# A change to a kernel

A Trainium2 kernel in raw Bass. Each change is traced through the code before it is run; then its result is given, and at the end why.

## The inputs

From the reference program:

~~~python
kernel_name = 'mk_gnn_preln_d4_gnn_r8_8488b8'
~~~

The reference program's inputs, by name, type and shape:

~~~text
x: float32 [6250, 128]
src: int32 [106250]
dst: int32 [106250]
edge_type_8: int32 [106250]
L0_gnn_Wl1: float32 [128, 128]
L0_gnn_bl1: float32 [128]
L0_gnn_Wr1: float32 [128, 128]
L0_gnn_gamma: float32 [128]
L0_gnn_beta: float32 [128]
L0_gnn_Wl2: float32 [128, 128]
L0_gnn_bl2: float32 [128]
L0_gnn_Wr2: float32 [128, 128]
L1_gnn_bases: float32 [2, 4, 128, 128]
L1_gnn_comp: float32 [2, 9, 4]
L1_gnn_root: float32 [2, 128, 128]
L1_gnn_bias: float32 [2, 128]
L2_gnn_W1: float32 [128, 128]
L2_gnn_b1: float32 [128]
L2_gnn_W2: float32 [128, 128]
L2_gnn_b2: float32 [128]
L2_gnn_gamma: float32 [128]
L2_gnn_beta: float32 [128]
L3_gnn_node_anchor: float32 [5, 128]
L3_gnn_attn_w: float32 [5, 128]
L3_gnn_attn_b: float32 [5]
L3_gnn_edge_anchor: float32 [5, 128]
L3_gnn_edge_w: float32 [5, 256]
L3_gnn_edge_b: float32 [5]
~~~

## The kernel

This version passes the check below. Parts that the changes do not touch are left out, as marked.

~~~python
import concourse.bass as bass
from concourse import mybir
from concourse.alu_op_type import AluOpType as ALU
from contextlib import ExitStack
FP = mybir.dt.float32
I32 = mybir.dt.int32
BF = mybir.dt.bfloat16
ACT = mybir.ActivationFunctionType
AX = mybir.AxisListType
P = 128
N = 6250
E = 106250
NB = 50
# ... lines 14 to 23 left out
R = 8
# ... lines 25 to 29 left out
AW = P + R
# ... lines 31 to 36 left out
NORM_DVE = 30
UB = 5
UW = UB * 2 * A5
def gnn_stack(nc, x, src, dst, edge_type, Wl1, bl1, Wr1, gamma0, beta0, Wl2, bl2, Wr2,
# ... lines 41 to 43 left out
    with ctx:
        def sb(name, cols, dt=FP, parts=P):
            return ctx.enter_context(nc.sbuf_tensor(name, [parts, cols], dt))
# ... lines 47 to 57 left out
        H = sb("H", NB * P)
        O = sb("O", NB * P)
        T = sb("T", NB * P)
        A = sb("A", NB * AW)
        blocks = lambda t: t[:, 0:NB * P].rearrange("p (b f) -> p b f", f=P)
        by_feature = lambda t: t[:, 0:NB * P].rearrange("p (b f) -> p f b", f=P)
        X3, H3, O3, T3 = blocks(X), blocks(H), blocks(O), blocks(T)
        A3 = A[:, :].rearrange("p (b f) -> p b f", f=AW)
        AF = A3[:, :, 0:P]
        inv_deg = sb("inv_deg", NB)
        inv_cnt = sb("inv_cnt", NB * R)
        digits = sb("digits", NB * PARTS * R, BF)
        digits4 = digits[:, :].rearrange("p (b t r) -> p b t r", t=PARTS, r=R)
        src_i = sb("src_i", COLS, I32)
        xw_i = sb("xw_i", COLS, I32)
        et_f = sb("et_f", COLS)
# ... lines 74 to 83 left out
        outside = sb("outside", GT)
# ... lines 85 to 89 left out
        G = [sb(f"G{g}", GT * AW) for g in range(4)]
        G3 = [t[:, :].rearrange("p (j f) -> p j f", f=AW) for t in G]
        S = sb("S", 2 * GT * 2 * P)
        S3 = [S[:, i * GT * 2 * P:(i + 1) * GT * 2 * P].rearrange("p (j d) -> p j d", d=2 * P) for i in range(2)]
        dst_b = [sb(f"dst_b{i}", GT * P, I32) for i in range(2)]
        iota = sb("iota", 2 * P)
        iota_p = sb("iota_p", 1)
        ident = sb("ident", P)
        ones = sb("ones", P)
        row_mask = sb("row_mask", 1)
        WT = sb("WT", 4 * P)
        PRJ = sb("PRJ", P)
        Wcat = [sb(f"Wcat{l}", (R + 1) * P) for l in range(2)]
        W1s, W2s = sb("W1s", P), sb("W2s", P)
        rows = sb("rows", 9 * P)
        BL1, GA0, BE0, BL2, B10, B11, B2, GA2, BE2 = (rows[:, i * P:(i + 1) * P] for i in range(9))
# ... lines 106 to 114 stand in the diff
        var = sb("var", P)
        sd = sb("sd", P)
        part = sb("part", P)
        raw_i = [O[:, a * COLS:(a + 1) * COLS].bitcast(I32) for a in range(3)]
        raw3 = [r.rearrange("t (c p) -> t c p", p=P) for r in raw_i]
        raw_f = [O[:, (3 + a) * COLS:(4 + a) * COLS] for a in range(3)]
        blk_t = T[:, 0:COLS].bitcast(I32)
        blk_f = T[:, COLS:2 * COLS]
        tile_lo, tile_hi = T[:, 2 * COLS:2 * COLS + 8], T[:, 2 * COLS + 8:2 * COLS + 16]
        diag = T[:, 2 * COLS + P:2 * COLS + P + 14 * P].rearrange("p (c t) -> p c t", t=P)
# ... lines 125 to 132 left out
        row_stats = T[:, 0:NB * 6]
# ... lines 134 to 166 left out
        bank = [psum[:, i * 512:(i + 1) * 512] for i in range(8)]
# ... lines 168 to 193 left out
        digits_ready = sem("digits_ready")
        mixed = sem("mixed")
# ... lines 196 to 216 left out
        staged_d = sem("staged_d")
        staged_a = sem("staged_a")
        transposed = sem("transposed")
        t_copied = sem("t_copied")
        multiplied = sem("multiplied")
        evac_d = sem("evac_d")
        evac_a = sem("evac_a")
        hidden = sem("hidden")
        hidden_c = sem("hidden_c")
# ... lines 226 to 244 left out
        rest_table_in = sem("rest_table_in")
        rest_staged = sem("rest_staged")
        rest_gathered = [sem(f"rest_gathered{z}") for z in range(7)]
        rest_step = [sem(f"rest_step{z}") for z in range(7)]
# ... lines 249 to 258 left out
        SAGE1, SAGE2, HOP1, HOP2, GIN, PROJ, ANCHOR = range(7)
        BY_DVE, BY_ACT = (SAGE1, SAGE2, GIN, PROJ), (SAGE1, SAGE2, HOP1, HOP2, ANCHOR)
# ... lines 261 to 275 stand in the diff
        class Chain:
            def __init__(self, eng, sem):
                self.eng, self.sem, self.n = eng, sem, 0
            def __call__(self, ins):
                self.n += 1
# ... lines 281 to 287 stand in the diff
            return eng.If(eng.value_load(rest_i[0:1, 0:1], min_val=0, max_val=1) > 0)
        @block.sync
        def _(sp):
# ... lines 291 to 312 left out
            for to, of in loads:
                sp.dma_start(to, of).then_inc(weights_in, 16)
            sp.wait_ge(edges_in, 9 * 16)
            sp.dma_start(dst_rows.rearrange("(c t p) -> t c p", p=P, c=CHUNKS), raw3[1]).then_inc(dst_out, 16)
            def group_destinations(q, groups):
                with sp.Fori(0, groups // 2) as it:
                    for s in range(2):
# ... lines 320 to 322 left out
                        sp.dma_start(dst_b[s][:, :], dst_rows[bass.ds(edge, GT * P)].partition_broadcast(P)).then_inc(dst_in[s], 16)
            def store_h(first, last):
                in_table = h_table.rearrange("(b p) f -> p b f", p=P)
                sp.dma_start(in_table[:, first:last, :], H3[:, first:last, :]).then_inc(table_in, 16)
            def store_normed(v, norm, first):
                sp.wait_ge(h_first, first)
# ... lines 329 to 331 left out
                sp.wait_ge(h_act, NORM_ACT_STEPS * norm)
                store_h(NORM_DVE, NB)
# ... lines 334 to 339 left out
            sp.wait_ge(mixed, MIX_STEPS + 1)
            group_destinations(0, GROUPS)
            sp.wait_ge(prep_done, 1)
            with if_rest(sp):
                sp.wait_ge(rest_table, 1)
                sp.dma_start(cnt_table.rearrange("(b p) r -> p b r", p=P),
                             inv_cnt[:, :].rearrange("p (b r) -> p b r", r=R)).then_inc(rest_table_in, 16)
            for l in range(2):
                with sp.Fori(0, NB // 2) as it:
# ... lines 349 to 355 stand in the diff
                                     xw_out[s].rearrange("p (r f) -> p r f", f=P)).then_inc(xw_stored[s], 16)
# ... lines 357 to 360 left out
            for j in range(UB):
# ... lines 362 to 364 left out
            group_destinations(1, GROUPS + 4)
# ... lines 366 to 375 stand in the diff
        @block.gpsimd
        def _(pool):
# ... lines 378 to 381 left out
            def gather(to, table, idx, done):
                nc.gpsimd.indirect_dma_start(out=to, out_offset=None, in_=table,
# ... lines 384 to 391 left out
            def gather_rest(z, *tables):
                with if_rest(pool):
                    if z in (REST_WT, REST_L3):
                        pool.wait_ge(rest_table_in, 16 if z == REST_WT else 32)
# ... lines 396 to 401 left out
            def mix_weights():
                then = Chain(pool, mixed)
                pool.wait_ge(weights_in, 16 * WEIGHT_LOADS)
                for l in range(2):
# ... lines 406 to 415 left out
                    nc.gpsimd.tensor_tensor(relation(R), relation(R), root_s[:, l, :], ALU.add).then_inc(mixed, 1)
# ... lines 417 to 446 left out
        def _(act):
            def sqrt(to, of, v):
                act.wait_ge(to_root, v)
                nc.scalar.activation(to, of, ACT.Sqrt).then_inc(rooted, 1)
            def stage_pass(q, idx, more=None):
                with act.Fori(0, ITERS) as it:
                    for g in range(4):
                        act.wait_ge(windows_summed, GROUPS * q + it * 4 + g + 1)
                        nc.scalar.activation(stage[g][:, :], idx[:, bass.ds((it * 4 + g) * GT, GT)],
                                             ACT.Copy).then_inc(idx_staged, 1)
                        if more:
                            more(it, g)
            def one_hot_rows(q, it, g, to, used, used_at, meanwhile=None):
# ... lines 460 to 462 left out
                nc.scalar.activation(to[0], dst_b[g % 2][:, :], ACT.Abs, bias=neg_row[0][:, bass.ds(k, 1)])
                nc.scalar.activation(to[1], dst_b[g % 2][:, :], ACT.Abs, bias=neg_row[1][:, bass.ds(k, 1)]).then_inc(oht_abs, 1)
# ... lines 465 to 467 left out
                nc.scalar.activation(to[0], to[0], ACT.Relu, bias=1.0, scale=-1.0)
                nc.scalar.activation(to[1], to[1], ACT.Relu, bias=1.0, scale=-1.0).then_inc(oht_ready, 1)
            def block_loop(i, stage_block=None, late=None):
                w = width_in(i)
# ... lines 472 to 478 stand in the diff
                    if stage_block and not is_block(b, steps - 1):
                        act.wait_ge(transposed, n + 2)
                        stage_block(b + 1, 1 - s).then_inc(staged_a, 1)
                    act.wait_ge(transposed, n + 3)
                    if i != GIN:
                        act.wait_ge(multiplied, n + 1)
                    elif not is_block(b, 0, 1):
                        act.wait_ge(hidden, b - 1)
                    cols = P if i == ANCHOR else w
                    nc.scalar.activation(tT[s][0:parts, 0:cols], bank[6 + s][0:parts, 0:cols], ACT.Copy).then_inc(t_copied, 1)
                    if late and not is_block(b, 0):
# ... lines 490 to 496 stand in the diff
                    for j in range(5):
                        b = it * 5 + NORM_DVE + j
                        last = nc.scalar.activation(H[:, bass.ds(b * P, P)], X[:, bass.ds(b * P, P)], ACT.Relu,
                                                    bias=neg_mean[:, bass.ds(b, 1)], scale=stat2[:, bass.ds(b, 1)])
                    last.then_inc(h_act, 1)
            def squares(norm):
                for half in range(2):
# ... lines 504 to 511 stand in the diff
                act.wait_ge(edges_t, c + 1)
                to = (src_f, dst_f, et_f)[c // 2]
                w = 4 * P if c % 2 == 0 else 3 * P
                nc.scalar.activation(to[:, (c % 2) * 4 * P:(c % 2) * 4 * P + w], bank[c % 2][:, 0:w], ACT.Copy).then_inc(edges_c, 1)
            act.wait_ge(w_t, 1)
            nc.scalar.activation(WT[:, :], bank[2][:, :], ACT.Copy).then_inc(w_c, 1)
            nc.scalar.activation(PRJ[:, :], bank[3][:, 0:P], ACT.Copy).then_inc(w_c, 1)
            sqrt(stat2[:, :], stat[:, :], 1)
            normalise(1)
# ... lines 521 to 545 stand in the diff
            act.wait_ge(h_ready, 5)
# ... lines 547 to 554 stand in the diff
            sqrt(stat2[:, :], stat[:, :], 8)
            normalise(4)
            act.wait_ge(h_ready, 6)
            block_loop(PROJ)
            act.wait_ge(soft_in, 1)
            nc.scalar.activation(n5[0], n5[0], ACT.Exp).then_inc(soft_exp, 1)
            def stage_16(it, u):
                act.wait_ge(logits_done, it + 1)
                nc.scalar.activation(stage16[u][:, :], src_i[:, bass.ds(it * L16, L16)], ACT.Copy).then_inc(idx16, 1)
            def rows_ahead(it, u, g):
                lo = lo_l3[u][:, g * GT:(g + 1) * GT, :]
                def source_distances():
                    act.wait_ge(scattered, 4 if isinstance(it, int) else it * 4 + g - 3)
                    for j in range(GT):
                        last = nc.scalar.activation(lo[:, j, :], iota[:, 0:P], ACT.Abs,
                                                    bias=neg_lo[:, bass.ds(it * L16 + g * GT + j, 1)])
# ... lines 571 to 573 left out
                if g < 2:
                    act.wait_ge(lo_abs, it * 2 + g + 1)
                    nc.scalar.activation(lo, lo, ACT.Relu, bias=1.0, scale=-1.0).then_inc(lo_ready, 1)
# ... lines 577 to 597 left out
        def _(pe):
            pe.sem_inc(transposed, 2)
            pe.sem_inc(multiplied, 2)
# ... lines 601 to 624 left out
            nc.tensor.transpose(bank[3][:, 0:P], w_raw[:, 4, :], ident[:, :]).then_inc(w_t, 1)
# ... lines 626 to 664 left out
                last.then_inc(looked_up, 1)
            def block_loop(i, products, first=None):
# ... lines 667 to 695 stand in the diff
                    early(NB - 1, 1)
                for m in range(steps_of(i) - lag, steps_of(i)):
# ... lines 698 to 705 stand in the diff
                    if not (isinstance(m, int) and m < 2):
                        pe.wait_ge(evac_a, NB * l + m - 1)
                    nc.tensor.matmul(bank[2 + 2 * s][:, :], tT[s][:, 0:P], Wcat[l][:, 0:4 * P], start=True, stop=True)
                    nc.tensor.matmul(bank[3 + 2 * s][:, :], tT[s][:, 0:P], Wcat[l][:, 4 * P:8 * P], start=True, stop=True)
                    return nc.tensor.matmul(bank[s][:, 0:P], tT[s][:, 0:P], Wcat[l][:, 8 * P:9 * P], start=True, stop=True)
                return products
# ... lines 712 to 721 stand in the diff
            pe.wait_ge(prep_done, 1)
            sum_pass(0, AW)
            rest_pass(REST_SAGE1, AW)
            block_loop(SAGE1, sage(0, 1))
            node_sums(1)
            node_sums(2)
            pe.wait_ge(digits_ready, 1)
            sum_pass(1, P, look_up_counts)
            rest_pass(REST_SAGE2, P)
            block_loop(SAGE2, sage(2, 3))
            pe.wait_ge(mixed, MIX_STEPS + 1)
            for l in range(2):
                block_loop(HOP1 + l, hop(l))
                sum_pass(2 + l, P)
                rest_pass(REST_HOP1 + l, P)
            sum_pass(4, P)
            rest_pass(REST_GIN, P)
# ... lines 739 to 745 stand in the diff
                    for j in range(GT):
                        t = g * GT + j
# ... lines 748 to 805 left out
            pe.wait_ge(anchors_in, 16 * 2 * UB)
            block_loop(ANCHOR, anchor_sums)
        @block.vector
        def _(dve):
            V = nc.vector
            ch = Chain(dve, dve_done)
            over = lambda t, a, b: t.unsqueeze(2).broadcast_to([P, a, b])
# ... lines 813 to 826 left out
            dve.sem_inc(evac_d, 2)
# ... lines 828 to 837 left out
            V.tensor_scalar(ident[:, :], iota[:, 0:P], iota_p[:, :], None, ALU.is_equal).then_inc(ident_done, 1)
# ... lines 839 to 848 left out
            for i, t in enumerate((tile_lo, tile_hi)):
                for c in range(CHUNKS):
                    V.tensor_scalar(diag[:, i * CHUNKS + c, :], ident[:, :], t[:, c:c + 1], None, ALU.mult).then_inc(ranges_d, 1)
# ... lines 852 to 895 left out
            def wait_for_normed(v):
                dve.wait_ge(h_ready, v)
                dve.wait_ge(h_act, NORM_ACT_STEPS * normed[0])
            norms = [0]
            def batch_norm(gamma, beta):
# ... lines 901 to 903 left out
                halves = [slice(0, NB // 2), slice(NB // 2, NB)]
                over_blocks = lambda t: t.unsqueeze(1).broadcast_to([P, NB // 2, P])
# ... lines 906 to 911 stand in the diff
                for half, to in enumerate((part, var)):
                    dve.wait_ge(squared, 2 * norms[0] + half + 1)
                    last = V.reduce_sum(to[:, :], H3[:, halves[half], :].rearrange("p b f -> p f b"), AX.X)
# ... lines 915 to 918 left out
                ch(V.reciprocal(sd[:, :], sd[:, :]))
                ch(V.tensor_tensor(sd[:, :], sd[:, :], gamma, ALU.mult))
                scale = lambda at: V.tensor_tensor(T3[:, at, :], T3[:, at, :], over_blocks(sd[:, :]), ALU.mult)
                return halves, scale, over_blocks(beta)
            def sum_pass(q, weights=None, more=None, beside=()):
                cols = AW if q == 0 else P
# ... lines 925 to 937 left out
                V.memset(A[:, :], 0.0).then_inc(sums_added, 1)
                windows(0, 0, 0)
                def iteration(it, beside):
                    at = [dve.value_load(blk_i[0:1, bass.ds(it * 4 + g, 1)], min_val=0, max_val=NB - 2) for g in range(4)]
                    for g in range(4):
# ... lines 943 to 946 left out
                        to = A[:, bass.ds(at[g] * AW, 2 * AW)].rearrange("p (h f) -> p h f", f=AW)[:, :, 0:cols]
# ... lines 948 to 959 left out
            class Steps:
                def __init__(self, sem, k, steps):
                    self.sem, self.at, self.n, self.steps = sem, k * steps, 0, steps
                def __call__(self, ins):
                    self.n += 1
                    assert self.n <= self.steps
                    ins.then_inc(self.sem, 1)
                    dve.wait_ge(self.sem, self.at + self.n)
# ... lines 968 to 973 left out
            def rest_window(z, k, w, to, sums, weights=None, columns=None):
# ... lines 975 to 983 left out
                if to is not None:
                    V.tensor_tensor(to, to, sums, ALU.add).then_inc(rest_added, 1)
                    dve.wait_ge(rest_added, n)
                V.tensor_scalar(rest4[:, :], rest4[:, :], 2.0 * P, None, ALU.subtract).then_inc(rest_shift, 1)
                dve.wait_ge(rest_shift, n)
            def rest_pass(z, idx, cols, weights=None):
                with if_rest(dve):
                    with dve.Fori(0, GROUPS) as k:
# ... lines 992 to 994 left out
                        if cols == AW:
                            then(V.tensor_tensor(G3[0][:, :, P:AW], iota[:, 0:R].unsqueeze(1).broadcast_to([P, GT, R]),
                                                 over(et_f[:, bass.ds(k * GT, GT)], GT, R), ALU.is_equal))
# ... lines 998 to 1000 left out
                        with dve.Fori(0, WINDOWS) as w:
                            pair = lambda t: t.rearrange("p (h f) -> p h f", f=AW)[:, :, 0:cols]
                            rest_window(z, k, w, pair(A[:, bass.ds(w * 2 * AW, 2 * AW)]), pair(bank[0][:, 0:2 * AW]), weights, S3[0])
            def rest_weights():
                with if_rest(dve):
                    V.memset(rest_w[:, :], 0.0).then_inc(rest_table, 1)
                    dve.wait_ge(rest_table, 1)
                    with dve.Fori(0, GROUPS) as k:
                        then = Steps(rest_step[REST_WT], k, 11)
                        take_rest(then, k)
                        then(V.tensor_scalar(rest4[:, :], rest4[:, :], 0.0, None, ALU.max))
                        V.tensor_copy(stage[0][:, :], rest4[:, :]).then_inc(rest_staged, 1)
                        then(V.tensor_tensor(ohe[0], iota[:, 0:R].unsqueeze(1).broadcast_to([P, GT, R]),
                                             over(et_f[:, bass.ds(k * GT, GT)], GT, R), ALU.is_equal))
                        dve.wait_ge(rest_gathered[REST_WT], 16 * GT * (k + 1))
                        then(V.tensor_tensor(rest_sel, G3[0][:, :, 0:R], ohe[0], ALU.mult))
                        then(V.reduce_sum(rest_w[:, :], rest_sel, AX.X))
                        then(V.tensor_tensor(rest_w[:, :], rest_w[:, :], outside[:, :], ALU.mult))
                        w4 = wt[:, bass.ds(k * GT, GT)]
                        then(V.tensor_tensor(w4, w4, outside[:, :], ALU.subtract))
                        then(V.tensor_tensor(w4, w4, rest_w[:, :], ALU.add))
            def split(of, rest, parts, then):
                then(V.tensor_copy(parts[:, :, 0:A5], of))
                then(V.tensor_tensor(rest, of, parts[:, :, 0:A5], ALU.subtract))
                then(V.tensor_copy(parts[:, :, A5:2 * A5], rest))
                then(V.tensor_tensor(rest, rest, parts[:, :, A5:2 * A5], ALU.subtract))
                then(V.tensor_copy(parts[:, :, 2 * A5:], rest))
            def rest_attention():
                with if_rest(dve):
                    V.memset(rest_w[:, :], 0.0).then_inc(rest_table, 1)
                    dve.wait_ge(rest_table, 2)
                    with dve.Fori(0, GROUPS) as k:
                        then = Steps(rest_step[REST_L3], k, 21)
# ... lines 1034 to 1042 left out
                        V.tensor_tensor(z4, z4, over(m4, GT, A5), ALU.subtract).then_inc(rest_soft, 1)
# ... lines 1044 to 1059 left out
                        with dve.Fori(0, WINDOWS) as w:
                            rest_window(REST_L3, k, w, None, None, None, S_l3)
            def pick_weights(k, g):
                dve.wait_ge(looked_up, k + 3)
                by_digit = lambda t: t.rearrange("p (j t r) -> p j t r", t=PARTS, r=R)
                V.tensor_tensor(by_digit(wsel[g % 2]), by_digit(bank[4 + g % 2][:, 0:GT * DR]),
                                ohe[g % 2].unsqueeze(2).broadcast_to([P, GT, PARTS, R]), ALU.mult).then_inc(wt_picked, 1)
                dve.wait_ge(wt_picked, k + 1)
                V.reduce_sum(wt[:, bass.ds(k * GT, GT)], wsel[g % 2].rearrange("p (j d) -> p j d", d=DR), AX.X).then_inc(wt_done, 1)
# ... lines 1069 to 1099 stand in the diff
                ch(V.tensor_tensor(mean[:, :], mean[:, :], diff[:, :], ALU.add))
                root(V.scalar_tensor_tensor(stat[:, :], mean[:, :], P / 2.0, total[:, :], ALU.mult, ALU.add))
                ch(V.tensor_scalar(stat2[:, :], stat2[:, :], L2_EPS, None, ALU.max))
                ch(V.reciprocal(stat2[:, :], stat2[:, :]))
            def source_columns():
# ... lines 1105 to 1112 left out
                for h in range(2):
                    ch(V.tensor_scalar(neg_row[h][:, :], lo_g[:, 0:GROUPS + 4], -float(P), iota_p[:, :], ALU.mult, ALU.subtract))
                    if h:
                        ch(V.tensor_scalar(neg_row[h][:, :], neg_row[h][:, :], float(P), None, ALU.subtract))
                ch(V.tensor_tensor(tmp_f[:, 0:GROUPS], hi_g[:, 0:GROUPS], lo_g[:, 0:GROUPS], ALU.subtract))
# ... lines 1118 to 1122 left out
            source_columns()
            wait_for_normed(1)
            sum_pass(0)
            rest_pass(REST_SAGE1, src_i, AW)
            cnt3 = A3[:, :, P:AW]
            inv3 = inv_cnt[:, :].rearrange("p (b r) -> p b r", r=R)
            ch(V.reduce_sum(inv_deg[:, :], cnt3, AX.X))
            ch(V.tensor_scalar(inv_deg[:, :], inv_deg[:, :], 1.0, None, ALU.max))
# ... lines 1131 to 1137 stand in the diff
                V.tensor_tensor(H3[:, at, :], T3[:, at, :], beta, ALU.add).then_inc(ready, 1)
            dve.wait_ge(h_ready, 2)
            ch(V.tensor_copy(cnt_i[:, :].rearrange("p (b r) -> p b r", r=R), cnt3))
            for d, mask in enumerate((0xFF, 0xFF00, 0xFF0000)):
                ch(V.tensor_scalar(cnt_d[:, :], cnt_i[:, :], mask, None, ALU.bitwise_and))
                ch(V.tensor_copy(digits4[:, :, d, :], cnt_d[:, :].rearrange("p (b r) -> p b r", r=R)))
            ch(V.tensor_scalar(inv3, cnt3, 1.0, None, ALU.max))
            V.reciprocal(inv_cnt[:, :], inv_cnt[:, :]).then_inc(digits_ready, 1)
            dve.wait_ge(digits_ready, 1)
            sum_pass(1, more=pick_weights)
            dve.wait_ge(wt_done, GROUPS + 2)
            rest_pass(REST_SAGE2, src_i, P)
            sage(SAGE2, BL2)
            ch(V.tensor_tensor(T3, O3, by_block(stat2[:, :]), ALU.mult))
            ch(V.tensor_tensor(X3, X3, T3, ALU.add))
            layer_norm()
            ch(V.tensor_scalar(wt[:, 0:TILES], wt[:, 0:TILES], 1.0, None, ALU.max))
            ch(V.reciprocal(wt[:, 0:TILES], wt[:, 0:TILES]))
            rest_weights()
            wait_for_normed(3)
            for l in range(2):
                def evacuate(m, s, pair):
                    if not (l == 0 and isinstance(pair, int) and pair == 0):
                        dve.wait_ge(xw_stored[s], 16 * ((NB // 2) * l + pair))
                    V.tensor_copy(xw_out[s][:, 0:4 * P], bank[2 + 2 * s][:, :])
                    return V.tensor_tensor(at_block(O, m), bank[s][:, 0:P], (B10, B11)[l], ALU.add)
                def halve(t):
                    return lambda b: V.tensor_scalar(at_block(t, b), at_block(t, b), 0.5, None, ALU.mult)
                def add_half_input(b):
                    V.scalar_tensor_tensor(at_block(X, b), at_block(H, b), 0.5, at_block(X, b), ALU.mult, ALU.add).then_inc(residual, 1)
# ... lines 1168 to 1171 left out
                sum_pass(2 + l, weights=wt, beside=(halve(H), halve(O)) if l == 0 else (add_half_input, add_half_self))
# ... lines 1173 to 1179 left out
            layer_norm()
# ... lines 1181 to 1196 stand in the diff
            ch(V.tensor_tensor(Q3, PRo[:, :, 2 * A5:3 * A5], anchors_of(ab[:, A5:]), ALU.add))
# ... lines 1198 to 1202 left out
            V.tensor_tensor(n5[0], n5[0], over(stat[:, :], NB, A5), ALU.subtract).then_inc(soft_in, 1)
# ... lines 1204 to 1210 left out
            with dve.Fori(0, ITERS // 2) as i2:
                for u in range(2):
                    it = i2 * 2 + u
                    step = [0]
                    def then(ins, meanwhile=None):
                        step[0] += 1
                        ins.then_inc(soft_step, 1)
                        if meanwhile:
                            meanwhile()
                        dve.wait_ge(soft_step, it * STEPS + step[0])
# ... lines 1221 to 1232 left out
                    def by_block_and_anchor(g):
                        dve.wait_ge(scattered, it * 4 + g + 1)
                        at = slice(g * GT, (g + 1) * GT)
                        V.tensor_tensor(M_l3[:, at, :].rearrange("p j (d a) -> p j d a", a=A5),
                                        hi_l3[:, at, :].unsqueeze(3).broadcast_to([P, GT, 49, A5]),
                                        b5[:, at, :].unsqueeze(2).broadcast_to([P, GT, 49, A5]), ALU.mult).then_inc(ready5, 1)
# ... lines 1239 to 1247 left out
                    V.tensor_tensor(z5, z5, over(m5, L16, A5), ALU.subtract).then_inc(soft_in, 1)
# ... lines 1249 to 1253 left out
                    V.tensor_tensor(b5, y5, over(r5, L16, A5), ALU.mult).then_inc(soft_mul, 1)
# ... lines 1255 to 1297 left out
~~~

## The check

Each version is built for the chip and then run in the instruction-level simulator with its race detector on. The run must end, and the outputs must be finite and agree with the reference within bounds. A version can fail by a data race, a semaphore race, a deadlock, NaN or inf, wrong values, a read of memory that it has not written, or a refusal by the build. The simulator fills memory that was never written with NaN and refuses most reads of bytes that still belong to an earlier tile.

## Change 1, to the kernel above

~~~diff
--- before.py
+++ after.py
@@ -106,9 +106,8 @@
         b1c = sb("b1c", 1)
         comp_b = sb("comp_b", 2 * (R + 1) * 4)
         ab = sb("ab", 2 * A5)
-        in_st = [sb(f"in_st{i}", 2 * P) for i in range(2)]
-        tT = [sb(f"tT{i}", 2 * P) for i in range(2)]
-        zT = [dst_b[i][:, 0:P].bitcast(FP) for i in range(2)]
+        in_st, tT = ([G[i][:, 0:4 * P], G[i + 1][:, 0:4 * P]] for i in (0, 2))
+        zT = [dst_b[i][:, 0:2 * P].bitcast(FP) for i in range(2)]
         stat = sb("stat", NB)
         stat2 = sb("stat2", NB)
         mu = sb("mu", P)
@@ -261,15 +260,21 @@
         steps_of = lambda i: NB // UB if i == ANCHOR else NB
         NORM_ACT_STEPS = (NB - NORM_DVE) // 5
         MIX_STEPS = 15
+        blocks_in = lambda i: {SAGE1: 2, SAGE2: 2, GIN: 2, PROJ: 2, ANCHOR: UB}.get(i, 1)
+        steps_of = lambda i: NB // blocks_in(i)
+        steps_before = lambda i, of=range(7): sum(steps_of(l) for l in of if l < i)
+        NORM_ACT_STEPS = (NB - NORM_DVE) // 5
+        MIX_STEPS = 15
         staged_d_before = lambda i: NB * sum(l < i for l in BY_DVE)
         staged_a_before = lambda i: NB * sum(l < i for l in BY_ACT)
-        def in_pairs(eng, body, blocks=NB):
+        def in_pairs(eng, body, steps):
+            quads = (steps - 5) // 4
             for b in range(4):
                 body(b, b % 2, b // 2)
-            with eng.Fori(1, (blocks - 2) // 4) as it:
+            with eng.Fori(1, quads + 1) as it:
                 for j in range(4):
                     body(it * 4 + j, j % 2, it * 2 + j // 2)
-            for b in (blocks - 2, blocks - 1):
+            for b in range(4 * quads + 4, steps):
                 body(b, b % 2, b // 2)
         def is_block(b, *these):
             return isinstance(b, int) and b in these
@@ -281,7 +286,7 @@
                 ins.then_inc(self.sem, 1)
                 self.eng.wait_ge(self.sem, self.n)
         def width_in(i):
-            return 2 * P if i in (SAGE1, SAGE2) else P
+            return {SAGE1: 4 * P, SAGE2: 4 * P, GIN: 2 * P, PROJ: 2 * P}.get(i, P)
         REST_SAGE1, REST_SAGE2, REST_WT, REST_HOP1, REST_HOP2, REST_GIN, REST_L3 = range(7)
         rest_sums_before = lambda z: {REST_SAGE1: 0, REST_SAGE2: 1, REST_HOP1: 2, REST_HOP2: 3, REST_GIN: 4, REST_L3: 5}[z]
         def if_rest(eng):
@@ -349,7 +354,7 @@
                     for s in range(2):
                         b = it * 2 + s
                         node = sp.snap(b * P, min_val=0, max_val=(NB - 1) * P)
-                        sp.wait_ge(evac_d, NB * (HOP1 + l) + b + 3)
+                        sp.wait_ge(evac_d, steps_before(HOP1 + l) + b + 3)
                         sp.sem_inc(sp_turn, 1)
                         sp.wait_ge(evac_a, NB * l + b + 1)
                         sp.dma_start(xw_table.rearrange("(r n) f -> n r f", r=R)[bass.ds(node, P), :, :],
@@ -366,10 +371,9 @@
             with if_rest(sp):
                 sp.wait_ge(rest_table, 2)
                 sp.dma_start(q_table.rearrange("(b p) a -> p b a", p=P), Q3).then_inc(rest_table_in, 16)
-            half = NB * ANCHOR + NB // UB // 2
-            sp.wait_ge(evac_d, half + 2)
+            sp.wait_ge(evac_d, steps_before(ANCHOR) + steps_of(ANCHOR) // 2 + 2)
             sp.dma_start(out[0:NB // 2 * P, :].rearrange("(b p) f -> p b f", p=P), X3[:, 0:NB // 2, :]).then_inc(stored, 16)
-            sp.wait_ge(evac_d, NB * ANCHOR + NB // UB + 2)
+            sp.wait_ge(evac_d, steps_before(ANCHOR) + steps_of(ANCHOR) + 2)
             sp.dma_start(out[NB // 2 * P:48 * P, :].rearrange("(b p) f -> p b f", p=P), X3[:, NB // 2:48, :]).then_inc(stored, 16)
             sp.dma_start(out[48 * P:N, :], X3[0:LAST, 48, :]).then_inc(stored, 16)
             sp.wait_ge(stored, 48)
@@ -472,7 +476,7 @@
                 parts = UW if i == ANCHOR else P
                 steps = steps_of(i)
                 def body(b, s, pair):
-                    n = NB * i + b
+                    n = steps_before(i) + b
                     if stage_block and is_block(b, 0):
                         act.wait_ge(transposed, n + 2)
                         stage_block(b, s).then_inc(staged_a, 1)
@@ -490,7 +494,7 @@
                         late(b - 1, 1 - s, pair - 1 + s)
                 in_pairs(act, body, steps)
                 if late:
-                    late(NB - 1, 1, NB // 2 - 1)
+                    late(steps - 1, (steps - 1) % 2, (steps - 1) // 2)
             def normalise(norm):
                 act.wait_ge(scales_ready, norm)
                 with act.Fori(0, NORM_ACT_STEPS) as it:
@@ -504,8 +508,8 @@
                     act.wait_ge(centred, 2 * (norm - 1) + half + 1)
                     at = slice(half * NB // 2, (half + 1) * NB // 2)
                     nc.scalar.activation(H3[:, at, :], T3[:, at, :], ACT.Square).then_inc(squared, 1)
-            def stage_h(cols):
-                return lambda b, s: nc.scalar.activation(in_st[s][:, cols], H[:, bass.ds(b * P, P)], ACT.Copy)
+            def stage_h(first, cols):
+                return lambda b, s: nc.scalar.activation(in_st[s][:, first:first + cols], H[:, bass.ds(b * cols, cols)], ACT.Copy)
             act.sem_inc(oht_abs, 2)
             act.sem_inc(t_copied, 2)
             for c in range(6):
@@ -521,25 +525,25 @@
             act.wait_ge(prep_done, 1)
             act.wait_ge(h_act, NORM_ACT_STEPS)
             stage_pass(0, src_i)
-            block_loop(SAGE1, stage_h(slice(P, 2 * P)))
+            block_loop(SAGE1, stage_h(2 * P, 2 * P))
             sqrt(stat2[:, :], stat[:, :], 2)
             squares(1)
             sqrt(sd[:, :], var[:, :], 3)
             act.wait_ge(h_ready, 2)
             stage_pass(1, src_i, lambda it, g: one_hot_rows(0, it, g, oht[g % 2], looked_up, it * 4 + g + 1))
-            block_loop(SAGE2, stage_h(slice(P, 2 * P)))
+            block_loop(SAGE2, stage_h(2 * P, 2 * P))
             sqrt(stat2[:, :], stat[:, :], 4)
             sqrt(stat2[:, :], stat[:, :], 5)
             normalise(2)
             for l in range(2):
                 def evacuate(m, s, pair):
-                    act.wait_ge(multiplied, NB * (HOP1 + l) + m + 3)
+                    act.wait_ge(multiplied, steps_before(HOP1 + l) + m + 3)
                     if not (l == 0 and isinstance(pair, int) and pair == 0):
                         act.wait_ge(xw_stored[s], 16 * ((NB // 2) * l + pair))
                     nc.scalar.activation(xw_out[s][:, 4 * P:8 * P], bank[3 + 2 * s][:, :], ACT.Copy).then_inc(evac_a, 1)
                 act.wait_ge(h_ready, 3 + l)
                 act.wait_ge(h_act, NORM_ACT_STEPS * 2)
-                block_loop(HOP1 + l, stage_h(slice(0, P)), evacuate)
+                block_loop(HOP1 + l, stage_h(0, P), evacuate)
                 stage_pass(2 + l, xw_i)
             sqrt(stat2[:, :], stat[:, :], 6)
             normalise(3)
@@ -547,8 +551,8 @@
             stage_pass(4, src_i)
             def relu_hidden(m, s, pair):
                 act.wait_ge(hidden, m + 1)
-                act.wait_ge(multiplied, NB * GIN + m + 1)
-                nc.scalar.activation(zT[s][:, :], bank[4 + s][:, 0:P], ACT.Relu, bias=b1c[:, :]).then_inc(hidden_c, 1)
+                act.wait_ge(multiplied, steps_before(GIN) + m + 1)
+                nc.scalar.activation(zT[s][:, :], bank[4 + s][:, 0:2 * P], ACT.Relu, bias=b1c[:, :]).then_inc(hidden_c, 1)
             block_loop(GIN, late=relu_hidden)
             squares(2)
             sqrt(sd[:, :], var[:, :], 7)
@@ -667,29 +671,26 @@
                 w = width_in(i)
                 lag = 2 if first else 1
                 def body(b, s, pair):
-                    n = NB * i + b
+                    n = steps_before(i) + b
                     if i in BY_DVE:
-                        pe.wait_ge(staged_d, staged_d_before(i) + b + 1)
+                        pe.wait_ge(staged_d, steps_before(i, BY_DVE) + b + 1)
                     if i in BY_ACT:
-                        pe.wait_ge(staged_a, staged_a_before(i) + b + 1)
+                        pe.wait_ge(staged_a, steps_before(i, BY_ACT) + b + 1)
                     pe.wait_ge(t_copied, n + 1)
-                    if w == 2 * P:
-                        nc.tensor.transpose(bank[6 + s][:, 0:P], in_st[s][:, 0:P], ident[:, :])
-                        last = nc.tensor.transpose(bank[6 + s][:, P:2 * P], in_st[s][:, P:2 * P], ident[:, :])
-                    else:
-                        last = nc.tensor.transpose(bank[6 + s][0:w, 0:P], in_st[s][:, 0:w], ident[:, :])
+                    for c in range(0, w, P):
+                        last = nc.tensor.transpose(bank[6 + s][:, c:c + P], in_st[s][:, c:c + P], ident[:, :])
                     last.then_inc(transposed, 1)
                     if first and not is_block(b, 0):
                         early(b - 1, 1 - s)
                     if not is_block(b, *range(lag)):
                         product(b - lag, (s + lag) % 2)
                 def early(m, s):
-                    pe.wait_ge(t_copied, NB * i + m + 3)
+                    pe.wait_ge(t_copied, steps_before(i) + m + 3)
                     first(m, s)
                 def product(m, s):
                     if not first:
-                        pe.wait_ge(t_copied, NB * i + m + 3)
-                    pe.wait_ge(evac_d, NB * i + m + 1)
+                        pe.wait_ge(t_copied, steps_before(i) + m + 3)
+                    pe.wait_ge(evac_d, steps_before(i) + m + 1)
                     products(m, s).then_inc(multiplied, 1)
                 in_pairs(pe, body, steps_of(i))
                 if first:
@@ -698,8 +699,11 @@
                     product(m, m % 2)
             def sage(wl, wr):
                 def products(m, s):
-                    nc.tensor.matmul(bank[2 + s][:, 0:P], tT[s][:, 0:P], WT[:, wl * P:(wl + 1) * P], start=True, stop=False)
-                    return nc.tensor.matmul(bank[2 + s][:, 0:P], tT[s][:, P:2 * P], WT[:, wr * P:(wr + 1) * P], start=False, stop=True)
+                    for j in range(2):
+                        to = bank[2 + s][:, j * P:(j + 1) * P]
+                        nc.tensor.matmul(to, tT[s][:, j * P:(j + 1) * P], WT[:, wl * P:(wl + 1) * P], start=True, stop=False)
+                        last = nc.tensor.matmul(to, tT[s][:, (2 + j) * P:(3 + j) * P], WT[:, wr * P:(wr + 1) * P], start=False, stop=True)
+                    return last
                 return products
             def hop(l):
                 def products(m, s):
@@ -712,10 +716,12 @@
             def gin_hidden(m, s):
                 if not is_block(m, 0, 1):
                     pe.wait_ge(hidden_c, m - 1)
-                nc.tensor.matmul(bank[4 + s][:, 0:P], W1s[:, :], tT[s][:, 0:P], start=True, stop=True).then_inc(hidden, 1)
+                nc.tensor.matmul(bank[4 + s][:, 0:2 * P], W1s[:, :], tT[s][:, 0:2 * P], start=True, stop=True).then_inc(hidden, 1)
             def gin(m, s):
                 pe.wait_ge(hidden_c, m + 1)
-                return nc.tensor.matmul(bank[2 + s][:, 0:P], zT[s][:, :], W2s[:, :], start=True, stop=True)
+                for j in range(2):
+                    last = nc.tensor.matmul(bank[2 + s][:, j * P:(j + 1) * P], zT[s][:, j * P:(j + 1) * P], W2s[:, :], start=True, stop=True)
+                return last
             def node_sums(v):
                 pe.wait_ge(to_sum, v)
                 nc.tensor.matmul(bank[4][:, 0:P], ones[:, :], part[:, :], start=True, stop=True).then_inc(summed, 1)
@@ -739,7 +745,11 @@
             block_loop(GIN, gin, gin_hidden)
             node_sums(3)
             node_sums(4)
-            block_loop(PROJ, lambda m, s: nc.tensor.matmul(bank[2 + s][:, 0:15], tT[s][:, 0:P], PRJ[:, 0:15], start=True, stop=True))
+            def project(m, s):
+                for j in range(2):
+                    last = nc.tensor.matmul(bank[2 + s][:, j * 15:(j + 1) * 15], tT[s][:, j * P:(j + 1) * P], PRJ[:, 0:15], start=True, stop=True)
+                return last
+            block_loop(PROJ, project)
             def look_up_logits(it, u, at):
                 def group(g):
                     pe.wait_ge(oht_ready, GROUPS + it * 4 + g + 1)
@@ -906,6 +916,7 @@
                 ch(mask(O3))
                 node_sum(V.reduce_sum(part[:, :], by_feature(O), AX.X))
                 ch(V.tensor_scalar(mu[:, :], bank[4][:, 0:P], 1.0 / N, None, ALU.mult))
+                dve.wait_ge(mixed, MIX_STEPS + 1)
                 V.tensor_tensor(T3[:, halves[0], :], O3[:, halves[0], :], over_blocks(mu[:, :]), ALU.subtract).then_inc(centred, 1)
                 ch(V.tensor_tensor(T3[:, halves[1], :], O3[:, halves[1], :], over_blocks(mu[:, :]), ALU.subtract))
                 mask(T3).then_inc(centred, 1)
@@ -1069,31 +1080,39 @@
             def block_loop(i, evacuate, stage_block=None, lag=1):
                 def body(b, s, pair):
                     if stage_block and is_block(b, 0):
-                        dve.wait_ge(transposed, NB * i + 2)
+                        dve.wait_ge(transposed, steps_before(i) + 2)
                         stage_block(b, s).then_inc(staged_d, 1)
                     if stage_block and not is_block(b, steps_of(i) - 1):
-                        dve.wait_ge(transposed, NB * i + b + 2)
+                        dve.wait_ge(transposed, steps_before(i) + b + 2)
                         stage_block(b + 1, 1 - s).then_inc(staged_d, 1)
                     if not is_block(b, *range(lag)):
                         out_of_psum(b - lag, (s + lag) % 2, pair - 1 if lag == 2 else pair - 1 + s)
                 def out_of_psum(m, s, pair):
-                    dve.wait_ge(multiplied, NB * i + m + 3)
+                    dve.wait_ge(multiplied, steps_before(i) + m + 3)
                     evacuate(m, s, pair).then_inc(evac_d, 1)
                 in_pairs(dve, body, steps_of(i))
                 for m in range(steps_of(i) - lag, steps_of(i)):
                     out_of_psum(m, m % 2, m // 2)
-                dve.wait_ge(evac_d, NB * i + steps_of(i) + 2)
+                dve.wait_ge(evac_d, steps_before(i) + steps_of(i) + 2)
             def at_block(t, b):
                 return t[:, bass.ds(b * P, P)]
+            in_two = lambda t: t.rearrange("p (b f) -> p b f", f=P)
+            two_blocks = lambda t, m: in_two(t[:, bass.ds(m * 2 * P, 2 * P)])
+            for_two = lambda t: t.unsqueeze(1).broadcast_to([P, 2, P])
             def sage(i, bias):
+                def statistics(m):
+                    for j in range(2):
+                        last = V.bn_stats(row_stats[:, bass.ds((m * 2 + j) * 6, 6)], at_block(O, m * 2 + j))
+                    return last
                 def evacuate(m, s, pair):
                     if not is_block(m, 0):
-                        dve.wait_ge(evac_d, NB * i + m + 2)
-                        V.bn_stats(row_stats[:, bass.ds((m - 1) * 6, 6)], at_block(O, m - 1))
-                    return V.tensor_tensor(at_block(O, m), bank[2 + s][:, 0:P], bias, ALU.add)
+                        dve.wait_ge(evac_d, steps_before(i) + m + 2)
+                        statistics(m - 1)
+                    return V.tensor_tensor(two_blocks(O, m), in_two(bank[2 + s][:, 0:2 * P]), for_two(bias), ALU.add)
                 block_loop(i, evacuate,
-                           lambda b, s: V.tensor_scalar(in_st[s][:, 0:P], A[:, bass.ds(b * AW, P)], inv_deg[:, bass.ds(b, 1)], None, ALU.mult))
-                ch(V.bn_stats(row_stats[:, (NB - 1) * 6:], at_block(O, NB - 1)))
+                           lambda b, s: V.tensor_tensor(in_two(in_st[s][:, 0:2 * P]), A3[:, bass.ds(b * 2, 2), 0:P],
+                                                        over(inv_deg[:, bass.ds(b * 2, 2)], 2, P), ALU.mult))
+                ch(statistics(NB // 2 - 1))
                 V.tensor_tensor(total[:, :], even_var, odd_var, ALU.add)
                 V.tensor_tensor(diff[:, :], even_mean, even_mean, ALU.mult)
                 ch(V.tensor_tensor(mean[:, :], odd_mean, odd_mean, ALU.mult))
@@ -1131,7 +1150,6 @@
             ch(V.reciprocal(inv_deg[:, :], inv_deg[:, :]))
             sage(SAGE1, BL1)
             ch(V.scalar_tensor_tensor(O3, O3, 0.0, by_block(stat2[:, :]), ALU.max, ALU.mult))
-            dve.wait_ge(mixed, MIX_STEPS + 1)
             halves, scale, beta = batch_norm(GA0, BE0)
             for at, ready in zip(halves, (h_first, h_ready)):
                 ch(scale(at))
@@ -1181,16 +1199,16 @@
             wait_for_normed(5)
             sum_pass(4, beside=(lambda b: V.tensor_tensor(at_block(X, b), at_block(X, b), BE2, ALU.add),))
             rest_pass(REST_GIN, src_i, P)
-            block_loop(GIN, lambda m, s, pair: V.tensor_tensor(at_block(O, m), bank[2 + s][:, 0:P], B2, ALU.add),
-                       lambda b, s: V.tensor_tensor(in_st[s][:, 0:P], A[:, bass.ds(b * AW, P)], at_block(H, b), ALU.add), lag=2)
+            block_loop(GIN, lambda m, s, pair: V.tensor_tensor(two_blocks(O, m), in_two(bank[2 + s][:, 0:2 * P]), for_two(B2), ALU.add),
+                       lambda b, s: V.tensor_tensor(in_two(in_st[s][:, 0:2 * P]), A3[:, bass.ds(b * 2, 2), 0:P], two_blocks(H, b), ALU.add), lag=2)
             halves, scale, _ = batch_norm(GA2, BE2)
             for at in halves:
                 ch(scale(at))
             ch(V.tensor_tensor(X3, X3, T3, ALU.add))
             layer_norm()
             wait_for_normed(6)
-            block_loop(PROJ, lambda m, s, pair: V.tensor_copy(T[:, bass.ds(m * 15 + 4096, 15)], bank[2 + s][:, 0:15]),
-                       lambda b, s: V.tensor_copy(in_st[s][:, 0:P], at_block(H, b)))
+            block_loop(PROJ, lambda m, s, pair: V.tensor_copy(T[:, bass.ds(m * 30 + 4096, 30)], bank[2 + s][:, 0:30]),
+                       lambda b, s: V.tensor_copy(in_st[s][:, 0:2 * P], H[:, bass.ds(b * 2 * P, 2 * P)]))
             anchors_of = lambda t: t.unsqueeze(1).broadcast_to([P, NB, A5])
             ch(V.memset(PT, 0.0))
             V.tensor_copy(PT[:, :, 0:A5], PRo[:, :, A5:2 * A5]).then_inc(p_ready, 1)
~~~

### Trace

1. Hunks in order.
- Buffers: `in_st` becomes `G[0]`,`G[1]` columns 0:512, `tT` becomes `G[2]`,`G[3]`, and `zT` becomes 256 columns of `dst_b`.
- Step tables: `blocks_in`, `steps_of`, `steps_before`, and `in_pairs` with `quads`. `width_in` becomes 512 for SAGE and 256 for GIN and PROJ.
- SP: `evac_d` thresholds for the xw stores and the output stores.
- ACT: `n`, `late` tail, `stage_h(first, cols)`, `evacuate`, `relu_hidden`.
- PE: `body`, `early`, `product`, `sage`, `gin_hidden`, `gin`, `project`; banks 2-7.
- DVE: the `mixed` wait moves into `batch_norm`; `block_loop`, `sage`, GIN and PROJ evacuate in pairs.

2. Sizes. `stage16` against four groups and `lo_l3[u][:, g * GT:(g + 1) * GT, :]` suggest GT=4, so G has 4*136=544 columns and 512 fit. `dst_b` has 512 columns and 256 fit. A SAGE transpose writes bank[6+s] columns 0:512, exactly one 2 KiB bank, as the Trainium skill's PSUM page allows.

3. `in_pairs`. For 50 steps: quads=11, a loop over 4..47, then 48 and 49. For 25: quads=5, a loop over 4..23, then 24. For 10: quads=1, 4..7, then 8 and 9. Each step runs once. Parity inside one loop holds.

4. Totals. `steps_before` gives SAGE1 0, SAGE2 25, HOP1 50, HOP2 100, GIN 150, PROJ 175, ANCHOR 200, with 10 more. The semaphores `transposed`, `multiplied`, `t_copied` and `evac_d` each start at 2, shown by the `sem_inc` lines. SP's first output store waits for 200+5+2=207, the second for 212; both match. `staged_d` for GIN starts at 50 and `staged_a` for HOP1 at 50, which match BY_DVE and BY_ACT.

5. Odd length: step 24 ends on s=0 and the next loop also starts on s=0. Could bank 6 be overwritten before step 24 is copied? PE's first transpose of SAGE2 waits for `t_copied` 26, which is 24 copies. However, `product(24)` of SAGE1 waits for 0+24+3=27 earlier on the same queue, so all 25 copies are done. For bank 2, DVE ends SAGE1 and GIN with `evac_d` at `steps_before(i)+25+2` before it stages SAGE2 and PROJ, and PE's next product depends on that staging. Closed for both.

6. SAGE arithmetic. DVE fills `in_st` 0:256 with two scaled A blocks and ACT fills 256:512 with two H blocks through `stage_h(2 * P, 2 * P)`, H at b*256. The matmuls use tT chunk j with wl and chunk 2+j with wr. Groups j=0 and j=1 share a bank and quadrants, but each closes before the other begins; the second `start` clears only bits and leaves finished data, as the PSUM page states. The output is two blocks plus a broadcast bias. `statistics(24)` covers blocks 48 and 49 at row_stats 288:300. Correct.

7. `in_st` inside G: does ACT write G[0] while the last gathers are live? ACT runs `stage_pass(0, src_i)`, then `stage_block(0)` after `transposed` 2, already met by the initial increment. Its last ordering against the sum pass is `windows_summed` at 208, for staging group 207. The initial value of `windows_summed` stands in lines left out. With an initial 4, groups 204-207 could still occupy G0..G3 and ACT's write to `G[0][:, 256:512]` would be unordered with group 204. With an initial 1, groups up to 206 are finished, those in G0 and G1 among them. This stays an open risk of a data race, not provable from the printed lines. GIN and PROJ are staged by DVE after its own sum pass, and HOP is preceded by `h_ready` waits.

8. The moved `mixed` wait now stands just before the first T3 subtraction. Earlier `batch_norm` lines work on O3, `part` and `mu`; the moved line precedes the T write. On the second call the value is long reached, so it cannot hang.

9. GIN on PE, 25 steps from base 150. In `body`, `early(b - 1, 1 - s)` runs for b=1..24, so it covers hidden products 0..23. One tail call must cover step 24. The tail reads:
`if first:` (last line of the hunk starting at old line 667) followed by `early(NB - 1, 1)`, printed in the kernel and lying between that hunk and the one starting at old line 698. Old lines 696 and 697 are in neither hunk, so the line is unchanged.

10. Is NB still the right count there? `early(m, s)` is now `pe.wait_ge(t_copied, steps_before(i) + m + 3)`. With m=49 it waits for 150+49+3=202. Before GIN, `t_copied` is 2+150=152; GIN adds 25, giving 177 at most. The passing kernel had 50 GIN steps from its own base, so the same call matched its last step.

11. Could anything raise `t_copied` to 202 while PE stands there? The increment comes from ACT's copy in `block_loop`, preceded by `act.wait_ge(transposed, n + 3)`. The PROJ copies need PROJ transposes, which PE issues only after GIN ends. So the count cannot pass 177. Moreover ACT's own tail `late(24, 0, 12)` waits for `hidden` 25, and PE has given only 24. DVE waits for `multiplied` for the last products. PE, ACT and DVE all stop.

12. Nothing skips the line: `block_loop(GIN, gin, gin_hidden)` passes `first`, and it is the only loop that does. The wait is outside any runtime `If`, so it is met on every run reaching GIN.

13. Remaining places. `relu_hidden` writes zT 256 wide and `gin` multiplies each half; `project` writes columns 0:30 and DVE copies them to T at m*30+4096. The two blocks come out in order, matching fifteen columns per block. PSUM sources and SBUF destinations are legal for DVE and ACT.

14. Weighing. The stall in GIN is certain on every schedule: PE waits for 202 where 177 is the ceiling. The possible race of ACT's staging on G[0] would come earlier but rests on an unprinted initial count. The forecast is a hang in the GIN block loop.

Verdict before the run: it deadlocks (chance of passing: 3 in 100).

### Result

The version failed with a data race.

~~~text
RaceCondition: Single-core race (core 0)
WRITE(G0) without proper synchronization with prior op READ(G0) which is PE instruction #1678, but this WRITE is only synchronized with PE instructions through #1672.
Prior Instruction I-3185 :  PE Matmult out=[dt.float32@psum_set+136:[[4096, 128], [1, 136]]] in=[dt.float32@G0_set+136:[[544, 128], [1, 136]], dt.float32@S_set+384:[[2048, 128], [1, 128]]] start_tensor_calc=False stop_tensor_calc=False tile_size=(128, 128) tile_position=(0, 0) 
Current Instruction I-1380 : ACT Activation wait:S[transposed]>=2 out=[dt.float32@G0_set+256:[[544, 128], [1, 256]]] in=[dt.float32@H_set:[[6400, 128], [1, 256]], 0, 1, 0] func=ActivationFunctionType.Copy  update:S[staged_a]++1
~~~

## Trying a fix

Step 7 found this: I-1380, ACT's `stage_h` copy, waits only for `transposed` 2 and overwrites G0 columns 256:512; PE's sum-pass matmul I-3185 (#1678) still reads G0 from column 136, beyond the synchronized #1672. ACT needs DVE's end-of-pass signal; HOP1 likewise after `rest_weights`. Steps 9-12's hang remains.

~~~diff
--- before.py
+++ after.py
@@ -223,4 +223,5 @@
         hidden = sem("hidden")
         hidden_c = sem("hidden_c")
+        rest_weighed = sem("rest_weighed")
         xw_stored = [sem(f"xw_stored{i}") for i in range(2)]
         p_ready = sem("p_ready")
@@ -479,4 +480,6 @@
                     n = steps_before(i) + b
                     if stage_block and is_block(b, 0):
+                        if i in BY_DVE:
+                            act.wait_ge(staged_d, steps_before(i, BY_DVE) + 1)
                         act.wait_ge(transposed, n + 2)
                         stage_block(b, s).then_inc(staged_a, 1)
@@ -543,4 +546,5 @@
                     nc.scalar.activation(xw_out[s][:, 4 * P:8 * P], bank[3 + 2 * s][:, :], ACT.Copy).then_inc(evac_a, 1)
                 act.wait_ge(h_ready, 3 + l)
+                act.wait_ge(rest_weighed, 1)
                 act.wait_ge(h_act, NORM_ACT_STEPS * 2)
                 block_loop(HOP1 + l, stage_h(0, P), evacuate)
@@ -695,5 +699,5 @@
                 in_pairs(pe, body, steps_of(i))
                 if first:
-                    early(NB - 1, 1)
+                    early(steps_of(i) - 1, (steps_of(i) - 1) % 2)
                 for m in range(steps_of(i) - lag, steps_of(i)):
                     product(m, m % 2)
@@ -1173,4 +1177,5 @@
             ch(V.reciprocal(wt[:, 0:TILES], wt[:, 0:TILES]))
             rest_weights()
+            dve.sem_inc(rest_weighed, 1)
             wait_for_normed(3)
             for l in range(2):
~~~

DVE stages block 0 only after its sum and rest passes, so `staged_d` 1 and 26 order ACT's SAGE writes after PE's reads. DVE's first staging needs nothing from ACT's, so no cycle appears. The GIN tail becomes `early(24, 0)`, waiting for 177, the reachable count. Remaining risks are ANCHOR's staging in G and waits in left-out lines, besides one added semaphore. A pass is more likely than not. Chance of passing: 72 in 100.

The patched version passed the check.

The run confirms that the patched version passes the simulator's check; it was not run on a chip. The `staged_d` wait for 1 cures the reported race, which lies in SAGE1, and the wait for 26 orders SAGE2's first staging in the same way; both give up the overlap of ACT's first SAGE staging with the end of the sum pass. The `rest_weighed` and `early` hunks were not tested alone, so no run shows that either is needed; the counts of steps 9 to 12 show it for `early`. Whether the run took the `if_rest` branch, where `rest_weighed` matters, is not printed. ANCHOR's first staging, whose lines are left out, gets no new wait.

## Why change 1 failed

The rule comes from the message: a write into reused memory must be ordered after the earlier reads, on whichever engine they run. Before the change `in_st` had its own tensor, which kept staging off G. A chip could compute wrong sums too: the Trainium skill's overview page says that engines run in parallel and only semaphores order them, so H could replace rows that PE still needs.

The trace in hindsight. Step 7 held the real place and left it open: "This stays an open risk of a data race, not provable from the printed lines." It weighed an initial `windows_summed` of 1 beside 4. The printed rotation of four `stage` and `G` buffers, with staging of group k waiting for k + 1, fits an initial 4, which likely means that group k - 4 is summed. The wait for 208 then leaves groups 204 to 207 open.

Step 14 consequently ranked the GIN hang above a race that SAGE1 meets earlier.

Step 7 also cleared HOP by its `h_ready` waits, which is not enough for HOP1. The printed `rest_weights` raises no `h_ready`, and DVE waits for the third one right after it. That count therefore does not order ACT's first HOP1 staging after the reads of `G3[0]` in `rest_weights`, on a run that takes the `if_rest` branch.

Steps 9 to 12 recount correctly. That second fault was never seen in a run, since the race stopped the simulator first; the patched version replaces the call.

To carry over. When a buffer is moved into memory that has another use, check that each engine's writes there are ordered, directly or through another engine, after every earlier read and write of those bytes. A wait placed before the last index staging covers only the groups summed by then.
